# A change to a kernel

A Trainium2 kernel in Tile for eight cores. Each change is traced through the code before it is run; then its result is given, and at the end why.

## The inputs

From the reference program:

~~~python
kernel_name = 'mk_conv_preact_d2_conv_nchw256_23fb9d'
~~~

The reference program's inputs, by name, type and shape, before any split over the cores:

~~~text
x: bfloat16 [16, 256, 64, 64]
L0_conv_base_kernel: bfloat16 [8, 32, 32, 3, 3]
L0_conv_ap_w1: bfloat16 [64, 256]
L0_conv_ap_b1: bfloat16 [64]
L0_conv_ap_w2: bfloat16 [8, 64]
L0_conv_ap_b2: bfloat16 [8]
L0_conv_meta_w1: bfloat16 [64, 256]
L0_conv_meta_b1: bfloat16 [64]
L0_conv_meta_w2: bfloat16 [256, 64]
L0_conv_meta_b2: bfloat16 [256]
L1_conv_Wq: bfloat16 [256, 256]
L1_conv_bq: bfloat16 [256]
L1_conv_Wkv: bfloat16 [512, 256]
L1_conv_bkv: bfloat16 [512]
L1_conv_Wproj: bfloat16 [256, 256]
L1_conv_bproj: bfloat16 [256]
L1_conv_dwc_w: bfloat16 [32, 1, 5, 5]
L1_conv_dwc_b: bfloat16 [32]
L1_conv_scale_param: bfloat16 [1, 1, 256]
~~~

## The kernel

This version passes the check below. Parts that the changes do not touch are left out, as marked.

~~~python
import heapq
import math
import ml_dtypes
import numpy as np
from concourse import bass, mybir
from concourse.libnrt import (
    PhysicalAddress,
    get_dma_mask_from_physical,
    logical_to_physical_core_id,
)
P = 128
BF = mybir.dt.bfloat16
F32 = mybir.dt.float32
AF = mybir.ActivationFunctionType
OP = mybir.AluOpType
HW = 4096
def input_shard_spec():
    return {"x": (("core_a", "core_b", "hbm"), None, None, None)}
def _constants():
    ident = np.eye(P, dtype=np.float32)
    ch = np.arange(P)
    q, co = ch // 32, ch % 32
# ... lines 23 to 38 left out
def run(stream):
    for _ in stream:
        pass
class _Tile:
    def __init__(self, rec, tag, shape, dtype):
        self.rec, self.tag, self.shape, self.dtype = rec, tag, list(shape), dtype
        self.slot, self.acc, self.views = None, [], {}
    def base(self, slot):
        if slot not in self.views:
# ... lines 48 to 53 left out
            if len(self.shape) > 2:
                names = "abcdefg"[: len(self.shape) - 1]
                sizes = dict(zip(names, self.shape[1:]))
                ap = ap.rearrange(f"p ({' '.join(names)}) -> p {' '.join(names)}", **sizes)
            self.views[slot] = ap
        return self.views[slot]
    def __getitem__(self, key):
        keys = key if isinstance(key, tuple) else (key,)
        box = []
        for d, n in enumerate(self.shape):
            k = keys[d] if d < len(keys) else slice(None)
            if isinstance(k, int):
                box.append((k, k + 1))
            else:
                a, b, s = k.indices(n)
                box.append((a, b))
        return _View(self, tuple(box), (("__getitem__", (key,), {}),))
class _View:
    def __init__(self, tile, box, ops):
        self.tile, self.box, self.ops = tile, box, ops
    def _with(self, name, *a, **k):
        return _View(self.tile, self.box, self.ops + ((name, a, k),))
    def __getitem__(self, key):
        return self._with("__getitem__", key)
    def rearrange(self, *a, **k):
        return self._with("rearrange", *a, **k)
    def unsqueeze(self, *a):
        return self._with("unsqueeze", *a)
    def to_broadcast(self, *a):
        return self._with("to_broadcast", *a)
    def real(self, slot=None):
        ap = self.tile.base(self.tile.slot if slot is None else slot)
        for name, a, k in self.ops:
            ap = getattr(ap, name)(*a, **k)
        return ap
    @property
    def shape(self):
        return self.real(self.tile.slot or 0).shape
    @property
    def free(self):
        return math.prod(self.shape[1:])
    @property
    def fast(self):
        return self.tile.dtype == BF and self.tile.rec.tags[self.tile.tag].space == "sbuf"
class _Part:
    def __init__(self, tile, n, off=None, size=None):
        self.tile, self.n, self.off, self.size = tile, n, off, size
    def __getitem__(self, key):
        if self.off is None:
            key = key if isinstance(key, tuple) else (key,)
            p, h, t = key + (slice(None),) * (3 - len(key))
            if isinstance(h, slice):
                return self.tile[p, self.n : self.n + 2, t]
            return self.tile[p, self.n + h, t]
        if not isinstance(key, tuple):
            key = (key, slice(None))
        a, b, _ = key[1].indices(self.size)
        return self.tile[key[0], self.n, self.off + a : self.off + b]
def _overlap(a, b):
    return all(x[0] < y[1] and y[0] < x[1] for x, y in zip(a, b))
class _Tag:
    def __init__(self, raw, space, nbytes):
        self.raw, self.space, self.nbytes = raw, space, nbytes
        self.free = [0.0] * len(raw)
        self.pinned = 0
class _Task:
    def __init__(self, key):
        self.key, self.opts, self.deps, self.tiles = key, [], set(), set()
        self.delay, self.done, self.at = 0.0, None, None
class _Engine:
    def __init__(self, rec, name):
        self.rec, self.name = rec, name
    def __getattr__(self, method):
        return lambda *a, **k: self.rec.add(self.name, method, a, k)
class _Pool:
    def __init__(self, rec, space, bufs):
        self.rec, self.space, self.bufs = rec, space, bufs
    def tile(self, shape, dtype, name=None, tag=None, bufs=None):
        rec = self.rec
        tag = tag or name
        size = math.prod(shape[1:]) * (2 if dtype == BF else 4)
        if tag not in rec.tags:
            nbytes = max(size, rec.sizes.get(tag, 0))
            rec.tags[tag] = _Tag(
                [
                    rec.pools[self.space].tile([P, nbytes // 4], F32, name=f"{tag}_{n}")
                    if self.space == "psum"
                    else rec.pools[self.space].tile([P, (nbytes + 3) // 4 * 2], BF, name=f"{tag}_{n}")
                    for n in range(bufs or self.bufs)
                ],
                self.space,
                nbytes,
            )
        assert size <= rec.tags[tag].nbytes, tag
        return _Tile(rec, tag, shape, dtype)
class _Recorder:
    LAT, SAME = 130.0, 110.0
    def __init__(self, nc, pools, sizes):
        self.nc, self.pools, self.sizes = nc, pools, sizes
        self.tags, self.tasks, self.follow = {}, [], set()
        self.key, self.open, self.capture, self.gate, self.shy = 0.0, None, None, None, 0.5
        self.vector, self.scalar = _Engine(self, "vector"), _Engine(self, "scalar")
        self.tensor, self.gpsimd = _Engine(self, "tensor"), _Engine(self, "gpsimd")
        self.sync = _Engine(self, "sync")
        self.start_at = {"vector": 0.0, "scalar": 0.0, "tensor": 0.0, "gpsimd": 0.0, "sync": 20000.0}
    def at(self, key):
        self.key, self.open = float(key), None
    def cut(self):
        self.open = None
    def after(self, *tiles):
        self.open = None if tiles else self.open
        self.follow = {a[0] for t in tiles for a in t.acc}
    def claim(self, *tiles):
        self.open.tiles.update(t.tile if isinstance(t, _Part) else t for t in tiles)
    def pin(self, tile):
        tag = self.tags[tile.tag]
        tile.slot = tag.pinned
        tag.pinned += 1
        tag.free[tile.slot] = None
        return tile
    def load(self, view, done, issue):
        t = _Task(-1)
        t.done = done
        issue(view.real())
        self._depend(t, [], [view])
        self.tasks.append(t)
    def call(self, engine, cost, reads, fn, after=(), delay=0.0):
        t = _Task(self.key)
        t.opts = [(engine, cost, [(None, fn, (), {})])]
        t.deps.update(after)
        t.delay = delay
        self._depend(t, reads, [])
        self.tasks.append(t)
        self.open = None
        return t
    def _views(self, method, a, k):
        writes = [k[n] for n in ("out", "accum_out") if n in k]
        reads = [v for n, v in k.items() if isinstance(v, _View) and n not in ("out", "accum_out")]
        rest = list(a)
        if "out" not in k:
            writes.append(rest.pop(0))
        reads += [v for v in rest if isinstance(v, _View)]
        return reads, writes
    def _depend(self, t, reads, writes, adds=False):
        for views, write in ((reads, False), (writes, "add" if adds else True)):
            for v in views:
                t.tiles.add(v.tile)
                for other, box, w in v.tile.acc:
                    if other is not t and (w or write) and not w == write == "add" and _overlap(box, v.box):
                        t.deps.add(other)
                if not v.tile.acc or v.tile.acc[-1] != (t, v.box, write):
                    v.tile.acc.append((t, v.box, write))
    def add(self, engine, method, a, k):
        if self.capture is not None:
            self.capture.append((engine, method, a, k))
            return
        self._record([(engine, method, a, k)])
    def alt(self, *fns):
        self.capture = []
        for fn in fns:
            fn()
        ops, self.capture = self.capture, None
        self._record(ops)
# ... lines 217 to 269 left out
    def order(self):
# ... lines 271 to 326 left out
        def soon(t, e, now):
            cost = next(o[1] for o in t.opts if o[0] == e)
            until, key = now + min(0.4 * cost, KEYS["hold"]), t.key - 2.0
            return any(r < until and p.key < key and len(p.opts) == 1 and p.opts[0][0] == e for r, _, p in pending)
        now, strict = 0.0, True
        while todo:
            progress = True
            while progress:
                progress = False
                while pending and pending[0][0] <= now:
                    _, _, t = heapq.heappop(pending)
                    for o in t.opts:
                        heapq.heappush(heaps[o[0]], (t.key + (self.shy if o[0] == "vector" and len(t.opts) > 1 else 0.0), t.i, t))
                for e in engines:
                    if engines[e] > now:
# ... lines 342 to 368 left out
                        heapq.heappush(events, now + cost)
                        finish(took, now, now + cost + (2500.0 if e == "sync" else 0.0), e)
                        result.append(took)
                        todo -= 1
                        progress = strict = True
            if pending:
                heapq.heappush(events, pending[0][0])
            while events and events[0] <= now:
                heapq.heappop(events)
            if not events:
                if not strict:
                    raise RuntimeError("the schedule is stuck")
                strict = False
                continue
            now = events[0]
        self.makespan = max(engines.values())
        return result
    def issue(self):
        fix = lambda v: v.real() if isinstance(v, _View) else v
        for t in self.order():
            for engine, method, a, k in t.calls:
                if engine is None:
                    method()
                else:
                    getattr(getattr(self.nc, engine), method)(*[fix(v) for v in a], **{n: fix(v) for n, v in k.items()})
KEYS = dict(conv0=0, proj=10, norm0=9, kv0=20, q00=45, d00=45, a00=58, q01=77, d01=87, a01=91, stats1=1, coef1=-18, conv1=26, norm1=62, kv1=73, q10=98, d10=134, a10=62, q11=116, d11=145, a11=169, shy=8, hold=500)
class _Kernel:
    def __init__(self, tc, ins, outs, solo=False):
        self.tc, self.nc, self.out, self.solo = tc, tc.nc, outs[0], solo
        self.ins = {k: v[tuple(slice(None) for _ in v.shape)] for k, v in ins.items()}
    def run(self):
        tc, nc = self.tc, self.nc
        with tc.sbuf_pool(name="sb", bufs=1) as sb, tc.psum_pool(name="pp", bufs=1) as pp, tc.tile_pool(name="dr", bufs=1, space=bass.MemoryType.DRAM) as self.dram:
            sizes = {"A": 1024, "B": 1024, "Q": 2048, "v1": 33 * 8 * 34 * 2, "att": 8192, "fm": 8192, "v0": 33 * 8 * 34 * 2}
            rec = self.rec = _Recorder(nc, {"sbuf": sb, "psum": pp}, sizes)
            self.const, self.big = _Pool(rec, "sbuf", 1), _Pool(rec, "sbuf", 2)
            self.work, self.small = _Pool(rec, "sbuf", 2), _Pool(rec, "sbuf", 2)
            self.psum = _Pool(rec, "psum", 7)
            if self.solo:
                self.body(None)
            else:
                self.rbuf = nc.dram_tensor("rbuf", [16, 256, HW], BF)
                with tc.collective(
                    replica_groups=[list(range(8))], shared_outs=[self.rbuf[:]], sems=8
                ) as cc:
                    cc.wait_entry_barrier(synchronizes=[self.rbuf[:]])
                    self.body(cc)
    def body(self, cc):
        tc, rec = self.tc, self.rec
        eng = mybir.EngineType
        s = [dict(img=n) for n in range(2)]
        s[0]["xc"] = self.load_x(0, 3.0)
        self.load_conv()
# ... lines 422 to 425 left out
        K = KEYS
        rec.shy = K["shy"]
        rec.at(-20)
        self.prepare_conv()
        rec.at(-10)
        self.stats(s[0])
        run(self.coefficients(s[0]))
        rec.at(K["conv0"])
        run(self.conv(s[0]))
        rec.at(K["proj"])
        run(self.prepare_proj())
        self.v = []
        rec.after(self.once)
        self.prepare_v(0)
        rec.after()
        rec.at(K["norm0"])
        run(self.norm2(s[0]))
        rec.at(K["kv0"])
        run(self.kv(s[0], 0))
        self.attention(s[0], 0, 0, K["q00"], K["d00"], K["a00"], cc)
        self.attention(s[0], 0, 1, K["q01"], K["d01"], K["a01"], cc)
        rec.at(K["stats1"])
        self.stats(s[1])
        rec.at(K["coef1"])
        run(self.coefficients(s[1]))
        rec.after(self.brep_tile)
        self.prepare_v(1)
        rec.after()
        rec.at(K["conv1"])
        run(self.conv(s[1]))
        rec.at(K["norm1"])
        run(self.norm2(s[1]))
        rec.at(K["kv1"])
        run(self.kv(s[1], 1))
        self.attention(s[1], 1, 0, K["q10"], K["d10"], K["a10"], cc)
        self.attention(s[1], 1, 1, K["q11"], K["d11"], K["a11"], cc)
        with tc.manual_schedule(engines={eng.PE, eng.DVE, eng.Activation, eng.Pool}):
            rec.issue()
    def ps(self, name="ps"):
        self.rec.cut()
        return self.psum.tile([P, 512], F32, name=name, tag="ps")
    def load_x(self, i, t):
        rec, nc = self.rec, self.nc
        xc = rec.pin(self.big.tile([P, 2, HW], BF, name="xc", tag="xc"))
        v = self.ins["x"][i].rearrange("(h p) y x -> p h (y x)", p=P)
        for h, a in ((1, 0), (0, 0), (0, 1), (1, 1)):
            t += 2.0 if i == 0 else 1.5
            w = slice(2048 * a, 2048 * a + 2048)
            rec.load(xc[:, h, w], 1000.0 * t, lambda ap: nc.sync.dma_start(out=ap, in_=v[:, h, w]))
        return xc
    def load_conv(self):
# ... lines 477 to 481 left out
        def load(q, pool_, shape, src, name, **kw):
            t = rec.pin(pool_.tile(shape, kw.pop("dt", BF), name=name, **kw))
            fill(q, t[:], src)
            return t
# ... lines 486 to 498 left out
        t4 = self.t4 = rec.pin(work.tile([4, 66], BF, name="t4", tag="B", bufs=8))
        fill(pool, t4[:, 0:2], ins["L0_conv_ap_b2"].rearrange("(h g) -> g h", h=2))
        fill(pool, t4[:, 2:66].rearrange("g (h o) -> g h o", h=2), ins["L0_conv_meta_b2"].rearrange("(h g o) -> g h o", h=2, g=4))
        t32 = self.t32 = rec.pin(work.tile([32, 9], BF, name="t32", tag="B", bufs=8))
        fill(pool, t32[:, 0:8], ins["L1_conv_bproj"].rearrange("(k q) -> q k", q=32))
        fill(pool, t32[:, 8:9], ins["L1_conv_dwc_b"].unsqueeze(1))
        b1 = self.b1b = rec.pin(const.tile([P, 1], BF, name="b1"))
# ... lines 506 to 508 left out
        w1 = self.w1 = rec.pin(work.tile([P, 256], BF, name="w1", tag="B", bufs=8))
# ... lines 510 to 513 left out
    def fill(self, queue, view, src):
        self.rec.load(view, self.rec.eta, lambda ap: queue.dma_start(out=ap, in_=src))
    def prepare_v(self, i):
        nc = self.rec
        v = self.const.tile([P, 33, 8, 34], BF, name=f"v{i}")
        for e in (0, 33):
            nc.gpsimd.memset(v[:, 0:32, :, e : e + 1], 0.0)
        nc.gpsimd.memset(v[:, 32], 1.0)
        self.v.append(v)
    def prepare_conv(self):
        nc, const, work = self.rec, self.const, self.work
        self.halfpi = const.tile([P, 1], F32, name="halfpi")
        nc.vector.memset(self.halfpi[:], math.pi / 2)
        self.pows = const.tile([P, 2, 16], F32, name="pows")
        nc.vector.memset(self.pows[:, 0], -0.5)
        nc.vector.memset(self.pows[:, 1], 0.5)
        self.inv_c = const.tile([P, 2], F32, name="inv_c")
        self.inv_r = work.tile([P, 256], F32, name="inv_r", tag="B", bufs=8)
        scr = const.tile([P, 2], F32, name="scr")
# ... lines 533 to 536 left out
        bt = work.tile([P, 18, 32], BF, name="bt", tag="Q", bufs=4)
# ... lines 538 to 541 left out
        btt = work.tile([P, 18, 32], BF, name="btt", tag="Q", bufs=4)
        nc.vector.transpose(out=btt[:].rearrange("p a b -> p (a b)"), in_=bt[:].rearrange("p a b -> p (a b)"))
        raw = btt[:].rearrange("p (h y x) o -> p h y x o", h=2, y=3)
        both = work.tile([P, 960], F32, name="basis_y", tag="att", bufs=1)
        half = both[:, 0:576].rearrange("p (h y x o) -> p h y x o", h=2, y=3, x=3)
        for y in (0, 2):
            nc.vector.tensor_tensor(out=half[:, :, y], in0=raw[:, :, y], in1=raw[:, :, 1], op=OP.subtract)
        nc.vector.tensor_copy(out=half[:, :, 1], in_=raw[:, :, 1])
        self.center = const.tile([P, 2, 32], F32, name="center")
        nc.gpsimd.tensor_copy(out=self.center[:], in_=raw[:, :, 1, 1])
        brep = const.tile([P, 3, 2, 3, 32, 8], BF, name="brep", tag="v1")
# ... lines 553 to 555 left out
        for n, x in enumerate((0, 2)):
            nc.vector.tensor_tensor(out=diff[:, n], in0=half[:, :, :, x], in1=half[:, :, :, 1], op=OP.subtract)
            nc.scalar.copy(
                self.brep[x].rearrange("p h y o t -> p (h y o) t"),
# ... lines 560 to 566 left out
        biases = const.tile([P, 66], F32, name="biases")
        nc.vector.tensor_copy(out=biases[:], in_=p[:, 0:66])
        self.ab2, self.mb2 = biases[:, 0:2], biases[:, 2:66].rearrange("p (h o) -> p h o", h=2)
        self.bp = const.tile([P, 8], F32, name="bpf")
        nc.vector.tensor_copy(out=self.bp[:], in_=p[:, 128:136])
        dwb = const.tile([P, 1], BF, name="dwb")
        nc.vector.tensor_copy(out=dwb[:], in_=p[:, 136:137])
        self.b1 = const.tile([P, 1], F32, name="b1f")
        nc.vector.tensor_copy(out=self.b1[:], in_=self.b1b[:])
        self.w1t = const.tile([P, 2, P], BF, name="w1t")
# ... lines 577 to 580 left out
        self.aw2 = const.tile([64, 8, 32], BF, name="aw2e")
        nc.vector.tensor_copy(out=self.aw2[:], in_=self.aw2b[:].unsqueeze(2).to_broadcast([64, 8, 32]))
        self.mw2 = const.tile([P, 256], BF, name="mw2t")
# ... lines 584 to 587 left out
        wpt = self.wpt = const.tile([P, 2, 256], BF, name="wpt")
# ... lines 589 to 594 left out
        for k in range(8):
            for q in range(4):
                for h in range(2):
                    nc.tensor.matmul(p[32 * q : 32 * q + 32, k : k + 1], lhsT=wpt[:, h, 32 * k : 32 * k + 32], rhs=dwb[:], start=h == 0, stop=h == 1, tile_position=(0, 32 * q))
        nc.vector.tensor_tensor(out=self.bp[:], in0=self.bp[:], in1=p[:, 0:8], op=OP.add)
        self.nbp = const.tile([P, 8], F32, name="nbp")
        nc.vector.tensor_scalar(out=self.nbp[:], in0=self.bp[:], scalar1=-1.0, scalar2=None, op0=OP.mult)
    def load_proj(self):
        rec, const, ins, work = self.rec, self.const, self.ins, self.work
        q, fill = self.nc.sync, self.fill
        self.wq = rec.pin(work.tile([P, 6, 256], BF, name="wq", tag="fm", bufs=1))
        fill(q, self.wq[:, 0:2, :], ins["L1_conv_Wq"].rearrange("(b p) c -> p b c", p=P))
        fill(q, self.wq[:, 2:6, :], ins["L1_conv_Wkv"].rearrange("(b p) c -> p b c", p=P))
        self.bqb = rec.pin(const.tile([P, 2], BF, name="bqb"))
        fill(q, self.bqb[:], ins["L1_conv_bq"].rearrange("(b p) -> p b", p=P))
        self.bkvb = rec.pin(work.tile([P, 512], BF, name="bkvb", tag="A", bufs=9))
        fill(q, self.bkvb[:], ins["L1_conv_bkv"].unsqueeze(0).to_broadcast([P, 512]))
    def prepare_proj(self):
# ... lines 613 to 620 left out
        self.wt = const.tile([P, 8, 768], BF, name="wt")
        once = const.tile([P, 2, 768], BF, name="once", tag="v0")
# ... lines 623 to 634 left out
        self.eps_c = const.tile([P, 2], F32, name="eps_c")
        nc.vector.tensor_scalar(out=self.eps_c[:], in0=inv_c[:], scalar1=1e-6, scalar2=None, op0=OP.mult)
        self.eps_r = const.tile([P, 256], F32, name="eps_r")
        nc.vector.tensor_scalar(out=self.eps_r[:], in0=inv_r[:], scalar1=1e-6, scalar2=None, op0=OP.mult)
        self.bq = const.tile([P, 2], F32, name="bqf")
        nc.vector.tensor_tensor(out=self.bq[:], in0=self.bqb[:], in1=inv_c[:], op=OP.mult)
        nc.vector.tensor_tensor(out=self.bq[:], in0=self.bq[:], in1=self.eps_c[:], op=OP.add)
        self.brow = const.tile([P, 512], BF, name="brow")
        bk = work.tile([P, 256], F32, name="bk", tag="B", bufs=8)
# ... lines 644 to 646 left out
        self.ones32 = const.tile([P, P], BF, name="ones32")
        nc.vector.memset(self.ones32[:], 1.0 / 32.0)
        self.zero = const.tile([P, P], BF, name="zero")
        nc.vector.memset(self.zero[:], 0.0)
        self.onec = const.tile([P, 1], BF, name="onec")
        nc.vector.memset(self.onec[:], 1.0)
        yield
    def load_band(self):
        nc, rec, q = self.nc, self.rec, self.nc.sync
        w = self.ins["L1_conv_dwc_w"]
        rows = self.dram.tile([2, 2, 127, 96], BF, name="rows")
# ... lines 658 to 666 left out
        self.band = rec.pin(self.const.tile([P, 128, 96], BF, name="band"))
# ... lines 668 to 676 left out
    def copy(self, out, in_):
        nc = self.rec
        nc.alt(lambda: nc.scalar.copy(out, in_), lambda: nc.vector.tensor_copy(out=out, in_=in_))
    def affine(self, out, in_, scale, bias):
        nc = self.rec
        nc.alt(
            lambda: nc.vector.tensor_scalar(out=out, in0=in_, scalar1=scale, scalar2=bias, op0=OP.mult, op1=OP.add),
            lambda: nc.scalar.activation(out, in_, AF.Identity, scale=scale, bias=bias),
        )
    def tt(self, out, a, b, op):
        nc = self.rec
        nc.alt(
            lambda: nc.vector.tensor_tensor(out=out, in0=a, in1=b, op=op),
            lambda: nc.gpsimd.tensor_tensor(out=out, in0=a, in1=b, op=op),
        )
    def square(self, out, in_, acc):
        nc = self.rec
        nc.alt(
            lambda: nc.scalar.activation(out, in_, AF.Square, accum_out=acc),
            lambda: nc.vector.scalar_tensor_tensor(out=out, in0=in_, scalar=1.0, in1=in_, op0=OP.mult, op1=OP.mult, accum_out=acc),
        )
    def powt(self, out, in_, which, n):
        self.rec.gpsimd.tensor_tensor(out=out, in0=in_, in1=self.pows[:, which, 0:n], op=OP.pow)
    def norm_params(self, me, n, ind, eps, name):
        nc, small = self.rec, self.small
        p = self.ps()
        nc.tensor.matmul(p[:, 0 : 2 * n], lhsT=ind, rhs=me[:].rearrange("p a b -> p (a b)"), start=True, stop=True)
        g = small.tile([P, n, 2], F32, name=name + "g")
        nc.vector.tensor_copy(out=g[:].rearrange("p a b -> p (a b)"), in_=p[:, 0 : 2 * n])
        var = small.tile([P, n], F32, name=name + "v")
        nc.vector.tensor_tensor(out=var[:], in0=g[:, :, 0], in1=g[:, :, 0], op=OP.mult)
        nc.vector.scalar_tensor_tensor(out=var[:], in0=g[:, :, 1], scalar=eps, in1=var[:], op0=OP.add, op1=OP.subtract)
        rstd = small.tile([P, n], F32, name=name + "r")
        self.powt(rstd[:], var[:], 0, n)
        return g, var, rstd
    def bn_moments(self, src, n, k, me, name, shift=None):
        nc, small = self.rec, self.small
        st = small.tile([P, n, k, 6], F32, name=name + "st")
        mv = small.tile([P, n, 2], F32, name=name + "mv")
# ... lines 716 to 718 left out
        for j in range(n):
            nc.vector.bn_aggr(out=mv[:, j, :], in_=st[:, j].rearrange("p a b -> p (a b)"))
        if shift is None:
            nc.vector.tensor_copy(out=me[:, :, 0], in_=mv[:, :, 0])
        else:
            nc.vector.tensor_tensor(out=me[:, :, 0], in0=mv[:, :, 0], in1=shift, op=OP.subtract)
        nc.vector.tensor_tensor(out=me[:, :, 1], in0=me[:, :, 0], in1=me[:, :, 0], op=OP.mult)
        nc.vector.tensor_tensor(out=me[:, :, 1], in0=me[:, :, 1], in1=mv[:, :, 1], op=OP.add)
    def stats(self, s):
        nc, small = self.rec, self.small
        xc = s["xc"]
        x1 = s["x1"] = self.big.tile([P, 2, 8, 512], BF, name="x1", tag="x1")
        acc = small.tile([P, 2], F32, name="acc")
        junk = x1[:, 0].rearrange("p k t -> p (k t)")
        nc.scalar.activation(junk[:, 0:2048], xc[:, 1, 0:2048], AF.Copy, accum_out=acc[:, 0:1])
        nc.scalar.activation(junk[:, 2048:4096], xc[:, 1, 0:2048], AF.Square, accum_out=acc[:, 1:2])
        me = s["me"] = small.tile([P, 2, 2], F32, name="ame")
        mb = small.tile([P, 1, 2], F32, name="amb")
# ... lines 737 to 740 left out
    def coefficients(self, s):
        nc, small, work = self.rec, self.small, self.work
        xc, me = s["xc"], s["me"]
        g, var, rstd = self.norm_params(me, 2, self.gm, 1e-5, "a")
        pooled = small.tile([P, 2], F32, name="pooled")
        nc.vector.tensor_tensor(out=pooled[:], in0=me[:, :, 0], in1=g[:, :, 0], op=OP.subtract)
        pooledb = small.tile([P, 2], BF, name="pooledb")
        nc.vector.tensor_tensor(out=pooledb[:], in0=pooled[:], in1=rstd[:], op=OP.mult)
# ... lines 749 to 752 left out
        hid = small.tile([P, 32], BF, name="hid")
# ... lines 754 to 757 left out
        th = small.tile([P, 2], F32, name="th")
        nc.vector.tensor_tensor(out=th[:], in0=p[:, 0:2], in1=self.ab2, op=OP.add)
        nc.scalar.activation(th[:], th[:], AF.Tanh)
        sc = small.tile([P, 2, 2], F32, name="sc")
# ... lines 762 to 764 left out
        u = small.tile([P, 2, 2, 8], F32, name="u")
        sn = sc[:, 0].unsqueeze(2).to_broadcast([P, 2, 8])
        cs = sc[:, 1].unsqueeze(2).to_broadcast([P, 2, 8])
        XX = self.xy[:, 0:8].unsqueeze(1).to_broadcast([P, 2, 8])
        YY = self.xy[:, 8:16].unsqueeze(1).to_broadcast([P, 2, 8])
        w = small.tile([P, 2, 2, 8], F32, name="uw")
# ... lines 771 to 774 left out
        nc.vector.tensor_tensor(out=u[:, 0], in0=u[:, 0], in1=w[:, 0], op=OP.add)
        nc.vector.tensor_tensor(out=u[:, 1], in0=u[:, 1], in1=w[:, 1], op=OP.subtract)
        lo = small.tile([P, 2, 2, 8], BF, name="lo")
        hi = small.tile([P, 2, 2, 8], BF, name="hi")
# ... lines 779 to 791 left out
        mod = small.tile([P, 2, 32], F32, name="mod")
# ... lines 793 to 795 left out
        std = small.tile([P, 2], F32, name="std")
        nc.vector.tensor_tensor(out=std[:], in0=var[:], in1=rstd[:], op=OP.mult)
        yield
        nmr = small.tile([P, 2], F32, name="nmr")
        nc.vector.scalar_tensor_tensor(out=nmr[:], in0=g[:, :, 0], scalar=-1.0, in1=rstd[:], op0=OP.mult, op1=OP.mult)
        rot = work.tile([P, 2, 2, 96, 8], BF, name="rot", tag="att", bufs=1)
        wr = s["wr"] = work.tile([P, 2, 9, 32], BF, name="wr")
        wc = small.tile([P, 2, 32], F32, name="wc")
        nc.vector.tensor_tensor(out=wc[:], in0=self.center[:], in1=mod[:], op=OP.mult)
        def tt(out, a, b, op):
            if s["img"]:
                self.tt(out, a, b, op)
            else:
                nc.vector.tensor_tensor(out=out, in0=a, in1=b, op=op)
        for h in range(2):
            t0, t1 = rot[:, 0, h], rot[:, 1, h]
            B = [self.brep_tile[:, x, h].rearrange("p y o t -> p (y o) t") for x in range(3)]
# ... lines 813 to 825 left out
                    in0=r0[:, :, e : e + 4],
                    in1=mod[:, h].unsqueeze(2).to_broadcast([P, 32, 4]),
                    op=OP.mult,
                )
            nc.vector.scalar_tensor_tensor(out=wr[:, h, 4], in0=self.eye32, scalar=std[:, h : h + 1], in1=wc[:, h], op0=OP.mult, op1=OP.add)
            for a in range(2):
                self.affine(xc[:, h, 2048 * a : 2048 * a + 2048], xc[:, h, 2048 * a : 2048 * a + 2048], rstd[:, h : h + 1], nmr[:, h : h + 1])
        p = self.ps()
        gq = small.tile([P, 2, 4], F32, name="gq")
        nc.vector.tensor_tensor(out=gq[:], in0=g[:, :, 0:1].to_broadcast([P, 2, 4]), in1=self.quad.unsqueeze(1).to_broadcast([P, 2, 4]), op=OP.mult)
        nc.tensor.matmul(p[:, 0:8], lhsT=self.same, rhs=gq[:].rearrange("p h g -> p (h g)"), start=True, stop=True)
        cbias = s["cbias"] = small.tile([P, 8], F32, name="cbias")
        nc.vector.tensor_tensor(out=cbias[:], in0=p[:, 0:8], in1=self.bp[:], op=OP.add)
        yield
    def conv(self, s):
        nc, small, work = self.rec, self.small, self.work
        xc, x1, wr, cbias = s["xc"], s["x1"], s["wr"], s["cbias"]
        sums = s["sums"] = small.tile([P, 2, 2, 2, 2], F32, name="sums")
        bst = s["bst"] = small.tile([P, 2, 2, 2, 6], F32, name="bst")
        xg = [xc[:, h].rearrange("p (y x) -> p y x", x=64) for h in range(2)]
        taps = [4, 0, 1, 2, 3, 5, 6, 7, 8]
        for h in range(2):
            for r in range(2):
                pp = [self.ps("cv") for _ in range(4)]
                for t in taps:
                    dy, dx = t // 3 - 1, t % 3 - 1
                    xa, xb = max(0, -dx), 64 - max(0, dx)
                    for c in range(4):
                        y0 = r * 32 + c * 8
                        ya, yb = max(0, -(y0 + dy)), 8 - max(0, y0 + 7 + dy - 63)
                        for g_ in range(4):
                            nc.tensor.matmul(
                                pp[g_][32 * c : 32 * c + 32, :].rearrange("p (y x) -> p y x", x=64)[:, ya:yb, xa:xb],
                                lhsT=wr[32 * g_ : 32 * g_ + 32, h, t, :],
                                rhs=xg[h][32 * g_ : 32 * g_ + 32, y0 + ya + dy : y0 + yb + dy, xa + dx : xb + dx],
                                start=t == 4,
                                stop=t == 8,
                                tile_position=(32 * g_, 32 * c),
                            )
                for w in range(2):
                    for e in range(2):
                        k = 4 * h + 2 * e + w
                        if e == 0:
                            nc.scalar.activation(x1[:, r, k, :], pp[w][:], AF.Identity, bias=cbias[:, k : k + 1], accum_out=sums[:, 0, h, w, r : r + 1])
                        else:
                            nc.vector.tensor_scalar(out=x1[:, r, k, :], in0=pp[2 + w][:], scalar1=cbias[:, k : k + 1], scalar2=None, op0=OP.add)
                for w in range(2):
                    for e in range(2):
                        k = 4 * h + 2 * e + w
                        if e == 0:
                            junk = work.tile([P, 512], BF, name="junk", tag="B", bufs=8)
                            nc.scalar.activation(junk[:], x1[:, r, k, :], AF.Square, bias=self.nbp[:, k : k + 1], accum_out=sums[:, 1, h, w, r : r + 1])
                        else:
                            nc.vector.bn_stats(out=bst[:, h, w, r, :], in_=x1[:, r, k, :])
                yield
    def norm2(self, s):
        nc, small = self.rec, self.small
        x1, sums, bst = s["x1"], s["sums"], s["bst"]
        me2 = small.tile([P, 8, 2], F32, name="bme")
        mv = small.tile([P, 2, 2, 2], F32, name="bmv")
        m4 = me2[:].rearrange("p (h e g) w -> p h e g w", h=2, e=2)
        bp4 = self.bp[:].rearrange("p (h e g) -> p h e g", h=2, e=2)
        for h in range(2):
            for g_ in range(2):
                nc.vector.bn_aggr(out=mv[:, h, g_, :], in_=bst[:, h, g_].rearrange("p a b -> p (a b)"))
        nc.vector.tensor_tensor(out=m4[:, :, 1, :, 0], in0=mv[:, :, :, 0], in1=bp4[:, :, 1], op=OP.subtract)
        nc.vector.tensor_tensor(out=m4[:, :, 1, :, 1], in0=m4[:, :, 1, :, 0], in1=m4[:, :, 1, :, 0], op=OP.mult)
        nc.vector.tensor_tensor(out=m4[:, :, 1, :, 1], in0=m4[:, :, 1, :, 1], in1=mv[:, :, :, 1], op=OP.add)
        for w in range(2):
            nc.vector.tensor_tensor(out=m4[:, :, 0, :, w], in0=sums[:, w, :, :, 0], in1=sums[:, w, :, :, 1], op=OP.add)
            nc.vector.tensor_scalar(out=m4[:, :, 0, :, w], in0=m4[:, :, 0, :, w], scalar1=1.0 / 1024, scalar2=None, op0=OP.mult)
        nc.vector.tensor_tensor(out=m4[:, :, 0, :, 0], in0=m4[:, :, 0, :, 0], in1=bp4[:, :, 0], op=OP.subtract)
        yield
        g2, _, rstd2 = self.norm_params(me2, 8, self.ind, 1e-5, "b")
        gb = small.tile([P, 8], F32, name="gb")
        nc.vector.scalar_tensor_tensor(out=gb[:], in0=g2[:, :, 0], scalar=-1.0, in1=self.bp[:], op0=OP.mult, op1=OP.subtract)
        nc.vector.tensor_tensor(out=gb[:], in0=gb[:], in1=rstd2[:], op=OP.mult)
        yield
        xn = s["xn"] = self.big.tile([P, 2, 8, 512], BF, name="xn", tag="xc")
        for k in range(8):
            self.affine(xn[:, :, k, :], x1[:, :, k, :], rstd2[:, k : k + 1], gb[:, k : k + 1])
            if k % 2:
                yield
    def kv(self, s, i):
        nc, small, work = self.rec, self.small, self.work
        xn, v = s["xn"], self.v[i]
        kvp = s["kvp"] = self.psum.tile([P, 2, 132], F32, name="kvp", tag="kvp", bufs=1)
        nc.tensor.matmul(kvp[:].rearrange("p a b -> p (a b)"), lhsT=self.zero[:], rhs=self.brow[:, 0:264], start=True, stop=False)
        def group(r, jp, col):
            pp = [self.ps(f"pk{c}") for c in range(4)]
            for j in range(2):
                for k in range(9):
                    for c in range(4):
                        q = slice(32 * c, 32 * c + 32)
                        t = (2 * jp + j) * P
                        dst = pp[c][:, 256 * j : 256 * j + 256]
                        if k == 0:
                            nc.tensor.matmul(dst, lhsT=self.ones32[q, :], rhs=self.brow[q, col - 256 : col], start=True, stop=False, tile_position=(32 * c, 0))
                        else:
                            nc.tensor.matmul(dst, lhsT=xn[q, r, k - 1, t : t + P], rhs=self.wt[q, k - 1, col : col + 256], start=False, stop=k == 8, tile_position=(32 * c, 0))
            return pp
        def accumulate(k1, r, jp):
            for c in range(4):
                nc.cut()
                for j in range(2):
                    rp = r * 16 + 4 * c + 2 * jp + j
# ... lines 932 to 941 left out
        for u in range(len(units) + 2):
# ... lines 943 to 971 left out
            if u < 4:
                pp = group(r, jp, 256)
                if i == 0 and u % 2:
                    pairs = [work.tile([P, 4, 256], BF, name="kp", tag="q3", bufs=6) for _ in range(4)]
                    k1, k2 = ([_Part(pairs[2 * w + c // 2], 2 * (c % 2)) for c in range(4)] for w in range(2))
                else:
                    k1 = [work.tile([P, 2, 256], BF, name="k1", tag="A", bufs=9) for _ in range(4)]
                    k2 = [work.tile([P, 2, 256], BF, name="k2", tag="B", bufs=8) for _ in range(4)]
                n1 = small.tile([P, 8], F32, name="n1k", bufs=3)
                n3 = small.tile([P, 8], F32, name="n3k", bufs=3)
                rt = small.tile([P, 8], F32, name="rt", bufs=3)
# ... lines 983 to 991 left out
            if 1 <= u < 5:
# ... lines 993 to 996 left out
                yield
        nc.cut()
        nc.tensor.matmul(kvp[:].rearrange("p a b -> p (a b)"), lhsT=self.zero[:], rhs=self.brow[:, 0:264], start=False, stop=True)
        kvm = s["kvm"] = work.tile([P, 2, P], BF, name="kvmi")
        ksum = s["ksum"] = work.tile([P, 2, 8], BF, name="ksumi")
# ... lines 1002 to 1009 left out
    def q_mm(self, s, r, qh):
        nc, work, xn = self.rec, self.work, s["xn"]
        if qh == 0:
            s["q3", r] = []
            last = (s["img"], r) == (1, 1)
            if last:
                s["late"] = self.const.tile([P, 4, 2048], BF, name="late", tag="v0")
                nc.after(self.v[0])
            if (s["img"], r) == (1, 0):
                nc.after(s["kvp"])
                nq = s["nq", r] = self.psum.tile([P, 160], F32, name="nq", tag="kvp", bufs=1)
# ... lines 1021 to 1024 left out
        for k in range(8):
            for c in range(4):
                q = slice(32 * c, 32 * c + 32)
                nc.tensor.matmul(pp[c][:], lhsT=self.wt[q, k, qh * P : qh * P + P], rhs=xn[q, r, k, :].rearrange("p (l n) -> p l n", n=P)[:, :, ::-1], start=k == 0, stop=k == 7, tile_position=(32 * c, 0))
        if (s["img"], r) == (1, 1):
            q3 = [_Part(s["late"], 2 + qh, 1024 * e, 1024) for e in range(2)]
        else:
            q3 = [work.tile([P, 1024], BF, name="q3", bufs=6) for _ in range(2)]
# ... lines 1033 to 1038 left out
    def q_cube(self, s, r, qh):
        nc, work = self.rec, self.work
        q2 = s["q2", r, qh] = [work.tile([P, 1024], BF, name="q2", tag="Q", bufs=4) for _ in range(2)]
        for e in range(2):
            qq = s["q3", r][qh][e][:]
            nc.scalar.activation(q2[e][:], qq, AF.Square)
            self.tt(qq, qq, q2[e][:], OP.mult)
    def q_six(self, s, r, qh):
        nc, work = self.rec, self.work
        q6 = s["q6", r, qh] = [work.tile([P, 1024], BF, name="q6", tag="Q", bufs=4) for _ in range(2)]
        for e in range(2):
            nc.scalar.activation(q6[e][:], s["q3", r][qh][e][:], AF.Square)
    def q_norm(self, s, r, qh):
        nc, nq = self.rec, s["nq", r]
        for w, src in ((0, s["q2", r, qh]), (1, s["q6", r, qh])):
            for e in range(2):
                nc.cut()
                for b in range(8):
                    l = 16 * w + 8 * e + b
                    nc.tensor.matmul(nq[:, l : l + 1], lhsT=src[e][:, P * b : P * b + P], rhs=self.onec[:], start=False, stop=False)
    def q_den(self, s, r):
        nc, small, nq, q3, ksum = self.rec, self.small, s["nq", r], s["q3", r], s["ksum"]
        nc.cut()
        for l in range(16):
            t = slice(P * (l % 8), P * (l % 8) + P)
            for h in range(2):
                nc.tensor.matmul(nq[:, 32 + 8 * l : 40 + 8 * l], lhsT=q3[h][l // 8][:, t], rhs=ksum[:, h, :], start=False, stop=False)
        nc.cut()
        nc.tensor.matmul(nq[:, 0:160], lhsT=self.zero[:], rhs=self.brow[:, 0:160], start=False, stop=True)
        et = s["et", r] = small.tile([P, 16], F32, name="et")
# ... lines 1069 to 1071 left out
        den = s["den", r] = small.tile([P, 16, 8], F32, name="den", bufs=2)
        nc.vector.tensor_tensor(out=den[:], in0=nq[:, 32:160].rearrange("p (l k) -> p l k", k=8), in1=et[:].unsqueeze(2).to_broadcast([P, 16, 8]), op=OP.add)
        nc.vector.reciprocal(den[:], den[:])
    def dwc(self, s, i, r, n):
        nc, v = self.rec, self.v[i]
        if n == 0:
            s["fm", r] = self.work.tile([P, 16, 8, 32], BF, name="fm", tag="xc" if (s["img"], r) == (1, 1) else "fm", bufs=1)
# ... lines 1079 to 1094 left out
    def attend(self, s, r, c):
        nc, work, kvm, q3, den = self.rec, self.work, s["kvm"], s["q3", r], s["den", r]
        at = s["at", r, c] = []
        nc.after(s["et", r])
        for l0 in (4 * c, 4 * c + 2):
            p = self.ps()
            a = work.tile([P, 2, 256], BF, name="at", tag="A", bufs=9)
# ... lines 1102 to 1114 left out
    def turn(self, s, r, c):
        nc = self.rec
        nc.after()
        if c == 0:
            if (s["img"], r) == (1, 1):
                s["att", r] = _Part(s["late"], 0)
            else:
                s["att", r] = self.work.tile([P, 2, 2048], BF, name="att", tag="att", bufs=1)
        att, at, fm = s["att", r], s["at", r, c], s["fm", r]
# ... lines 1124 to 1130 left out
    def project(self, s, i, r, k, cc):
        nc, att, x1 = self.rec, s["att", r], s["x1"]
        p = self.ps()
        residual = s["img"] == 0
        if residual:
            nc.tensor.matmul(p[:], lhsT=self.ident, rhs=x1[:, r, k, :], start=True, stop=False)
        for h in range(2):
            for c in range(4):
# ... lines 1139 to 1146 left out
        if residual:
            self.copy(x1[:, r, k, :], p[:])
        else:
            nc.vector.tensor_tensor(out=x1[:, r, k, :], in0=p[:], in1=x1[:, r, k, :], op=OP.add)
        if k % 4 == 3:
            self.store(i, r, k // 4, x1[:, r, k - 3 : k + 1], cc)
    def project_half(self, s, i, b, cc):
        nc, att, x1 = self.rec, s["att", 1], s["x1"]
        for kp in range(4):
            p = self.ps()
            for e in range(2):
                nc.tensor.matmul(
                    p[64 * e : 64 * e + 64, :],
                    lhsT=self.ident[:, 64 * b : 64 * b + 64],
                    rhs=x1[:, 1, 2 * kp + e, :],
                    start=True,
                    stop=False,
                    tile_position=(0, 64 * e),
                )
            for h in range(2):
                for e in range(2):
                    for c in range(2):
# ... lines 1169 to 1177 left out
                        )
            self.copy(x1[:, 0, 4 * b + kp, :], p[:])
        self.store(i, 1, b, x1[:, 0, 4 * b : 4 * b + 4], cc)
    def attention(self, s, i, r, q, d, a, cc):
        rec = self.rec
# ... lines 1183 to 1209 left out
    def out_view(self, t, b, r, h, j):
        if r == 0:
            return t[b][P * h : P * h + P, 512 * j : 512 * j + 512].rearrange("(k q) n -> q k n", q=32)
        e, t0 = j // 2, 2048 + 1024 * h + 512 * (j % 2)
        return t[b][:, t0 : t0 + 512].rearrange("(k e q) n -> e q k n", q=32, e=2)[e]
    def piece(self, t, b, r, h):
        return t[b][P * h : P * h + P, 0:2048] if r == 0 else t[b][:, 2048 + 1024 * h : 3072 + 1024 * h]
    def store(self, i, r, h, x1, cc):
        rec, view = self.rec, x1
        if cc is None:
            sent = rec.call("gpsimd", 1000.0, [view], lambda: self.local(view.real(), i, r, h))
            rec.call("gpsimd", 100.0, [], lambda: None, after=[sent], delay=12000.0)
            return
        sent = rec.call("gpsimd", 1000.0, [view], lambda: self.send(view.real(), i, r, h, cc))
        rec.call("gpsimd", 100.0, [], lambda: self.collect(i, r, h, cc), after=[sent], delay=12000.0)
    def local(self, x1, i, r, h):
        out = self.out.rearrange("b c y x -> b c (y x)")
        for c in range(4):
            self.nc.sync.dma_start(out=self.out_view(out, i, r, h, c), in_=x1[32 * c : 32 * c + 32])
    def arms(self):
        for arm in self.tc.SwitchCoreId([mybir.EngineType.Pool, mybir.EngineType.SP], n=128):
            rank = arm.logical % 8
            yield arm, rank, arm.logical - rank
    def send(self, x1, i, r, h, cc):
        for arm, rank, base in self.arms():
            if rank == 0:
                self.local(x1, i, r, h)
                continue
            root = logical_to_physical_core_id(base)
            pa = PhysicalAddress.from_phys(root)
            for c in range(4):
                cc.remote_dma(
                    self.out_view(self.rbuf, 2 * rank + i, r, h, c),
                    x1[32 * c : 32 * c + 32],
                    remote_sem=cc.sems[4 * i + 2 * r + h],
                    pid=pa.pnc,
# ... lines 1246 to 1248 left out
    def collect(self, i, r, h, cc):
        nc, out = self.nc, self.out.rearrange("b c y x -> b c (y x)")
        for arm, rank, base in self.arms():
            if rank:
                continue
            phys = lambda r_: logical_to_physical_core_id(base + r_)
            total = 4 * sum(get_dma_mask_from_physical(phys(s), phys(0)).bit_count() for s in range(1, 8))
            piece = [self.piece(self.rbuf, 2 * s + i, r, h) for s in range(1, 8)]
            cc.wait_inc(cc.sems[4 * i + 2 * r + h], total, acquire=piece)
            for s in range(1, 8):
                nc.sync.dma_start(out=self.piece(out, 2 * s + i, r, h), in_=piece[s - 1])
def kernel(tc, ins, outs):
    _Kernel(tc, ins, outs).run()
~~~

## The check

Each version is built for the chip and then run in the instruction-level simulator with its race detector on. The run must end, and the outputs must be finite and agree with the reference within bounds. A version can fail by a data race, a semaphore race, a deadlock, NaN or inf, wrong values, a read of memory that it has not written, or a refusal by the build. The simulator fills memory that was never written with NaN and refuses most reads of bytes that still belong to an earlier tile. Tile gives a tile its slot at its first write; tiles of one tag take their slots in the order in which the code first writes them, while other ready work may be reordered; a deadlock over slots is found when the kernel is built. The race detector takes semaphore waits and drains, with what follows from them, as order. Queue order serves between TensorE's matmuls and transposes, except in the row-tile case below; on another engine it does not order a compute instruction's write after an earlier compute instruction's read, whatever the distance. It also counts as data races, when nothing orders them, two engines on one PSUM bank and 32-partition quadrant, reads included; two matmuls from different row tiles of one tiling mode into one bank and quadrant; and two Pool instructions in which different Q7 cores both read or both write the same 16 partitions, the cores being counted from each operand's start partition. A wait on an engine's compute instruction covers its earlier compute instructions. Most reads of SBUF or PSUM bytes last written under another tensor's name are refused, padding included.

## Change 1, to the kernel above

~~~diff
--- before.py
+++ after.py
@@ -391,7 +391,7 @@
                     method()
                 else:
                     getattr(getattr(self.nc, engine), method)(*[fix(v) for v in a], **{n: fix(v) for n, v in k.items()})
-KEYS = dict(conv0=0, proj=10, norm0=9, kv0=20, q00=45, d00=45, a00=58, q01=77, d01=87, a01=91, stats1=1, coef1=-18, conv1=26, norm1=62, kv1=73, q10=98, d10=134, a10=62, q11=116, d11=145, a11=169, shy=8, hold=500)
+KEYS = dict(conv0=0, proj=9, norm0=11, kv0=20, q00=47, d00=47, a00=60, q01=82, d01=89, a01=93, stats1=-1, coef1=-31, conv1=30, norm1=60, kv1=72, q10=100, d10=118, a10=80, q11=116, d11=143, a11=169, shy=5, hold=500)
 class _Kernel:
     def __init__(self, tc, ins, outs, solo=False):
         self.tc, self.nc, self.out, self.solo = tc, tc.nc, outs[0], solo
@@ -848,6 +848,8 @@
             for r in range(2):
                 pp = [self.ps("cv") for _ in range(4)]
                 for t in taps:
+                    if t in (2, 6):
+                        nc.cut()
                     dy, dx = t // 3 - 1, t % 3 - 1
                     xa, xb = max(0, -dx), 64 - max(0, dx)
                     for c in range(4):
@@ -883,27 +885,31 @@
         x1, sums, bst = s["x1"], s["sums"], s["bst"]
         me2 = small.tile([P, 8, 2], F32, name="bme")
         mv = small.tile([P, 2, 2, 2], F32, name="bmv")
-        m4 = me2[:].rearrange("p (h e g) w -> p h e g w", h=2, e=2)
-        bp4 = self.bp[:].rearrange("p (h e g) -> p h e g", h=2, e=2)
+        bp4 = self.bp[:].rearrange("p (h e g) -> p e h g", h=2, e=2)
+        v0, v1 = me2[:, 0:4, :].rearrange("p (h g) w -> p h g w", h=2), me2[:, 4:8, :].rearrange("p (h g) w -> p h g w", h=2)
         for h in range(2):
             for g_ in range(2):
                 nc.vector.bn_aggr(out=mv[:, h, g_, :], in_=bst[:, h, g_].rearrange("p a b -> p (a b)"))
-        nc.vector.tensor_tensor(out=m4[:, :, 1, :, 0], in0=mv[:, :, :, 0], in1=bp4[:, :, 1], op=OP.subtract)
-        nc.vector.tensor_tensor(out=m4[:, :, 1, :, 1], in0=m4[:, :, 1, :, 0], in1=m4[:, :, 1, :, 0], op=OP.mult)
-        nc.vector.tensor_tensor(out=m4[:, :, 1, :, 1], in0=m4[:, :, 1, :, 1], in1=mv[:, :, :, 1], op=OP.add)
-        for w in range(2):
-            nc.vector.tensor_tensor(out=m4[:, :, 0, :, w], in0=sums[:, w, :, :, 0], in1=sums[:, w, :, :, 1], op=OP.add)
-            nc.vector.tensor_scalar(out=m4[:, :, 0, :, w], in0=m4[:, :, 0, :, w], scalar1=1.0 / 1024, scalar2=None, op0=OP.mult)
-        nc.vector.tensor_tensor(out=m4[:, :, 0, :, 0], in0=m4[:, :, 0, :, 0], in1=bp4[:, :, 0], op=OP.subtract)
+        nc.vector.tensor_tensor(out=v1[:, :, :, 0], in0=mv[:, :, :, 0], in1=bp4[:, 1], op=OP.subtract)
+        nc.vector.tensor_tensor(out=v1[:, :, :, 1], in0=v1[:, :, :, 0], in1=v1[:, :, :, 0], op=OP.mult)
+        nc.vector.tensor_tensor(out=v1[:, :, :, 1], in0=v1[:, :, :, 1], in1=mv[:, :, :, 1], op=OP.add)
+        tot = small.tile([P, 2, 2, 2], F32, name="tot")
+        nc.vector.tensor_tensor(out=tot[:], in0=sums[:, :, :, :, 0], in1=sums[:, :, :, :, 1], op=OP.add)
+        nc.vector.tensor_scalar(out=v0[:, :, :, 1], in0=tot[:, 1], scalar1=1.0 / 1024, scalar2=None, op0=OP.mult)
+        nc.vector.scalar_tensor_tensor(out=v0[:, :, :, 0], in0=tot[:, 0], scalar=1.0 / 1024, in1=bp4[:, 0], op0=OP.mult, op1=OP.subtract)
         yield
         g2, _, rstd2 = self.norm_params(me2, 8, self.ind, 1e-5, "b")
         gb = small.tile([P, 8], F32, name="gb")
-        nc.vector.scalar_tensor_tensor(out=gb[:], in0=g2[:, :, 0], scalar=-1.0, in1=self.bp[:], op0=OP.mult, op1=OP.subtract)
+        nc.vector.scalar_tensor_tensor(
+            out=gb[:].rearrange("p (e h g) -> p e h g", h=2, e=2), in0=g2[:, :, 0].rearrange("p (e h g) -> p e h g", h=2, e=2),
+            scalar=-1.0, in1=bp4, op0=OP.mult, op1=OP.subtract,
+        )
         nc.vector.tensor_tensor(out=gb[:], in0=gb[:], in1=rstd2[:], op=OP.mult)
         yield
         xn = s["xn"] = self.big.tile([P, 2, 8, 512], BF, name="xn", tag="xc")
         for k in range(8):
-            self.affine(xn[:, :, k, :], x1[:, :, k, :], rstd2[:, k : k + 1], gb[:, k : k + 1])
+            n = k // 2 % 2 * 4 + k // 4 * 2 + k % 2
+            self.affine(xn[:, :, k, :], x1[:, :, k, :], rstd2[:, n : n + 1], gb[:, n : n + 1])
             if k % 2:
                 yield
     def kv(self, s, i):
~~~

### Trace

1. The diff, hunk by hunk.
- `KEYS`: seventeen numbers in the recorder's priority table change, among them `coef1` -18 to -31, `stats1` 1 to -1, `d10` 134 to 118, `a10` 62 to 80 and `shy` 8 to 5. No tag, buffer or semaphore is named.
- `conv`: `nc.cut()` before taps 2 and 6. It touches the task boundaries of the matmuls into the four `cv` tiles, tag `ps`, 7 slots.
- `norm2`, moments: `m4` gives way to `v0` and `v1` over `me2[:, 0:4]` and `me2[:, 4:8]`; `bp4` becomes e-major; a new small tile `tot` [P,2,2,2] F32 appears.
- `norm2`, `gb`: one scalar_tensor_tensor with 4-D views.
- `norm2`, apply: columns of `rstd2` and `gb` are taken at `n` in place of `k`.

2. Does the new column order agree everywhere? The producers in `conv` use `k = 4 * h + 2 * e + w`. The new slot is `n = k // 2 % 2 * 4 + k // 4 * 2 + k % 2`, that is 4e+2h+w. By hand, k=0..7 gives n = 0, 1, 4, 5, 2, 3, 6, 7, a permutation. `v0` covers columns 0 to 3, viewed as (h g), so column 2h+g with e=0; `v1` covers 4+2h+g with e=1. For k=5 (h=1, e=0, w=1), n=3, which is `v0[:, 1, 1]`. For k=6 (h=1, e=1, w=0), n=6, which is `v1[:, 1, 0]`. Producer and consumer agree.

3. Is the bias matched? `bp4` is `"p (h e g) -> p e h g"`, so `bp4[:, 1]` at (h,g) reads bp column 4h+2+g, the old k for e=1. `bp4[:, 0]` reads 4h+g, the old k for e=0. In `gb`, out and in0 are split `(e h g)` over columns n, while in1 is the permuted `bp4`, so column n=5 (e=1, h=0, g=1) meets bp column 3, whose n is 5. This also holds.

4. The arithmetic of e=0. `sums` is [stat, h, w, r]; `tot` adds r=0 and r=1 for both stats, shape [2,2,2]. The old code scaled each stat by 1/1024 and then subtracted bp from the mean. The new one writes `tot[:, 1] / 1024` to w=1 and `tot[:, 0] / 1024 - bp` to w=0. The operands are the same: (in0 mult scalar) subtract in1. For e=1: mean minus bp, square, plus variance, unchanged. All 16 values of `me2` are written: `v0` w=1 and w=0, `v1` w=0 and w=1. No unwritten value reaches the matmul in `norm_params`.

5. `norm_params(me2, 8, self.ind, ...)` multiplies over partitions and treats the columns alike, so `g2`, `var` and `rstd2` come out in order n. `powt` uses a constant row. `me2` and `gb` are not stored in `s`, so no printed reader outside `norm2` still expects order k. `self.bp` and `self.nbp` keep order k, and `conv` reads them by k.

6. Are the new operands legal? All are F32 in SBUF on VectorE. `tot` in0 `sums[:, :, :, :, 0]` has steps 8, 4, 2, which merge into one run of step 2. `v0[:, :, :, 1]` merges likewise. `bp4` in `gb` has steps 2, 4, 1, three free dims that do not merge; out and in0 merge. The Trainium skill describes an operand as a start address and up to four step and count pairs with the partitions taken separately, and names three 3-D patterns for a two-tensor layout. Three free dims fit that. All start at partition 0, so both inputs begin in one quadrant.

7. Dependencies of the new views. `_View.box` comes from the first index only: `v0` has box columns 0:4, `v1` 4:8, and `me[:]` the whole. `_overlap` therefore orders both writers before the matmul, and the square `v1[..., 0]` after its write. `tot` has one writer and two readers under one name. Its tag, with two slots of 32 bytes, adds 64 bytes.

8. Can the cut in `conv` break accumulation? `taps = [4, 0, 1, 2, 3, 5, 6, 7, 8]` becomes three tasks: {4,0,1}, {2,3,5}, {6,7,8}. Only the first holds `start=t == 4`; tap 4 covers rows 0 to 7 and columns 0 to 63 in full, so every column is started. `start` clears only its own bank, and each `ps` tile is [P,512] F32 = 2048 bytes, one bank. Another task run between the chunks uses another slot, hence another bank, provided the four `cv` tiles keep their slots. The release rule (`finish`, `place`) is left out, but `t.tiles.add(v.tile)` registers the tiles with each task, and `ps()` tiles are already shared over several tasks, for instance written by PE and read by scalar and vector tasks.

9. Can chunk 3 pass chunk 2? The test `not w == write == "add"` drops an edge between two adds, so chunk 3 may depend on chunk 1 only. How `_record` sets `adds` is left out. If both are adds, their order does not change which terms are summed: both come after the starting chunk, and the drained readers see both, since a read against an "add" write does make an edge. The heap also orders by `(t.key, t.i)`, so the earlier chunk goes first when both are ready. The stop flag has no effect on the bits, as the Trainium skill states for PSUM.

10. Row tiles. `pp[g_]` is written only by row tile `32 * g_`, so one bank still sees one row tile in each chunk. The readers `pp[w]` wait for the last task on the tile.

11. Do the cuts make a slot deadlock? A conv group holds 4 of 7 `ps` slots between chunks, but chunks 2 and 3 ask for no new slot. A kv `group` wanting 4 waits until the conv group has given up a slot. `kvp` has its own bank, 7 + 1 = 8.

12. The keys. They only set priority; edges come from `_depend`, `after`, `follow` and `gate`. `coef1=-31` now sorts before `prepare_conv` (-20), but it reads `self.gm`, `brep_tile` and `center`, and its `me` comes from `stats` of image 1. `rot` shares `att` with one buffer, and image 1's could already precede image 0's by key (-18 against -10). A task holding `rot` needs nothing that waits on the other `rot`.

13. Later tags: `q3` has 6 slots, q01 at 82 still precedes q10 at 100, and attention at 60 frees the first four. `fm` order 47, 89, 118 is unchanged. `late` and `nq` keep their `nc.after`. The slot rules in `order` and `attention` are left out, so a stuck schedule cannot be excluded from print, yet no cycle appears.

14. Collectives: `collect` follows its own `sent` by edge, each piece has its own semaphore `4 * i + 2 * r + h`, and past the entry barrier the other ranks' sends wait on nothing from the root. A new order on Pool creates no cycle.

15. Weighing. The riskiest access is `gb` and `rstd2` read at `n`, closed by `n = k // 2 % 2 * 4 + k // 4 * 2 + k % 2`, which matches `v0`, `v1` and `bp4`. The next is the split accumulation, closed by `start=t == 4` lying in the first chunk and by one bank per tile. What is left is an unseen stuck schedule under the new keys. The forecast is a pass.

Verdict before the run: it passes the check (chance of passing: 89 in 100).

### Result

The version was refused by the build.

~~~text
AssertionError: scalar_tensor_tensor: in1 lowers to [[8, 128], [2, 2], [4, 2], [1, 2]], which has 3 free dimensions of more than one element; the compiler back end takes at most two besides the partition dimension (contiguous dimensions merge: slice or rearrange the operand so that they do, or issue one scalar_tensor_tensor per outer index) (the compiler back end: "ScalarTensorTensor instruction requires 2D or 3D inputs")
~~~

## Trying a fix

The build refuses in1 of a scalar_tensor_tensor: besides the partition pair [8, 128] it keeps [2, 2], [4, 2] and [1, 2], and at most two free dimensions are taken. `self.bp` has 8 columns, k = 4h + 2e + g, so `bp4` read in order e, h, g has exactly these pairs, none of which merge. Step 6 counts them but takes three as legal. The change set this off by passing the whole `bp4` in `gb`, where the old line read `self.bp[:]` as one run. A repair that keeps this `scalar_tensor_tensor` has to keep the permuted columns with at most two free dimensions per operand. One instruction for each e does so: `bp4[:, e]` leaves [4, 2], [1, 2]. The moments' `bp4[:, 0]` and `bp4[:, 1]` already have that form, and `sums` in `tot` merges, so nothing else needs mending.

~~~diff
--- before.py
+++ after.py
@@ -901,8 +901,10 @@
         g2, _, rstd2 = self.norm_params(me2, 8, self.ind, 1e-5, "b")
         gb = small.tile([P, 8], F32, name="gb")
-        nc.vector.scalar_tensor_tensor(
-            out=gb[:].rearrange("p (e h g) -> p e h g", h=2, e=2), in0=g2[:, :, 0].rearrange("p (e h g) -> p e h g", h=2, e=2),
-            scalar=-1.0, in1=bp4, op0=OP.mult, op1=OP.subtract,
-        )
+        for e in range(2):
+            nc.vector.scalar_tensor_tensor(
+                out=gb[:, 4 * e : 4 * e + 4].rearrange("p (h g) -> p h g", h=2),
+                in0=g2[:, 4 * e : 4 * e + 4, 0].rearrange("p (h g) -> p h g", h=2),
+                scalar=-1.0, in1=bp4[:, e], op0=OP.mult, op1=OP.subtract,
+            )
         nc.vector.tensor_tensor(out=gb[:], in0=gb[:], in1=rstd2[:], op=OP.mult)
         yield
~~~

Each half writes four columns of `gb` from the same four of `g2`, with in1 at two free dimensions, so the refusal goes and all 8 columns are written before the multiply, whose box overlaps both halves. The patch adds one VectorE instruction per image and no space. The build stopped early, so a later fault under the new keys and cuts may still be hidden; that is the main risk, and it looks modest. Chance of passing: 84 in 100.

The patched version passed the check.

The pass confirms that two instructions, each with `bp4[:, e]`, clear the refusal, and that neither the new keys nor the cuts in `conv` hid a second fault from this check; the patched version was not run on a chip. The patch cures the fault and gives up no part of the change, only the single `gb` instruction. The keys and cuts were tested only together, so neither is proven alone.

## Why change 1 failed

The deciding rule comes from the message and belongs to `scalar_tensor_tensor`: the compiler back end counts what is left of each operand after merging. Two neighbouring dimensions of more than one element merge only where the outer step equals the inner step times the inner count, and in the order e, h, g neither pair does. Before the change the flat `self.bp[:]` protected this line: all eight columns ran in the order of memory.

On a chip. The build refuses this version, so no program exists and nothing reaches a chip.

The trace in hindsight. Step 6 went wrong. It found the shape, then closed it with "Three free dims fit that". The limit it used comes from a general operand of four pairs and from a named two-tensor layout of three 3-D patterns; that `scalar_tensor_tensor` shares that limit was assumed, not checked. In the printed code the warning sign was that no other `scalar_tensor_tensor` whose operand shapes are printed has an operand that keeps three free dims.

Step 6 is right on `sums[:, :, :, :, 0]`: its steps 8, 4, 2 do merge into one run of step 2. That operand belongs to `tensor_tensor` and so says nothing about the other instruction.

Step 15 then ranked `n` and the split accumulation as the risks and dropped the operand. Step 1 miscounts: eighteen numbers in `KEYS` change, not seventeen, which has no bearing on the refusal. Step 5 says that `conv` reads `self.bp`; it reads `cbias`, which `coefficients` makes from `self.bp` in the same order k, so its conclusion stands. Steps 2 to 4 recount correctly, and the patched version relies on the column order that they establish. The stuck schedule that step 15 left open did not appear in the patched version.

To carry over. When a change gives `scalar_tensor_tensor` an operand with a new view, write its steps, merge what merges, and hold the count against that instruction's own limit of two free dims; a limit named for another instruction does not carry over.
